# A change to a kernel

A Trainium2 kernel in Tile for eight cores. Each change is traced through the code before it is run; then its result is given, and at the end why.

## The inputs

From the reference program:

~~~python
kernel_name = 'mk_macaron_d1_jaxref_r4_27bbfe'
~~~

The reference program's inputs, by name, type and shape, before any split over the cores:

~~~text
L0_attn_hidden_states: bfloat16 [2, 1024, 512]
L0_attn_Wq: bfloat16 [512, 1024]
L0_attn_Wk: bfloat16 [512, 1024]
L0_attn_Wv: bfloat16 [512, 2048]
L0_attn_Wg: bfloat16 [512, 2048]
L0_attn_Ws: bfloat16 [512, 1024]
L0_attn_Wo: bfloat16 [2048, 512]
L0_attn_g_norm_weight: bfloat16 [128]
L0_ffn_w_router: bfloat16 [2, 512]
L0_ffn_w_fc: bfloat16 [2, 2048, 512]
L0_ffn_w_proj: bfloat16 [2, 512, 2048]
~~~

## The kernel

This version passes the check below.

~~~python
from concourse import mybir
import concourse.bass as bass
F32 = mybir.dt.float32
BF = mybir.dt.bfloat16
AF = mybir.ActivationFunctionType
ALU = mybir.AluOpType
AX = mybir.AxisListType
CORES = ("core_a", "core_b", "hbm")
GROUPS = [list(range(8))]
def input_shard_spec():
    return {
        "L0_attn_hidden_states": ("core_a", ("core_b", "hbm"), None),
        "L0_attn_Wq": (None, CORES),
        "L0_attn_Wk": (None, CORES),
        "L0_attn_Wv": (None, CORES),
        "L0_attn_Wg": (None, CORES),
        "L0_attn_Ws": (None, CORES),
    }
def kernel(tc, ins, outs):
    nc = tc.nc
    PS = bass.MemoryType.PSUM
    x_d = ins["L0_attn_hidden_states"]
    out_d = outs[0]
    with (
        tc.sbuf_pool(name="const", bufs=1) as const,
        tc.sbuf_pool(name="wts", bufs=1) as wts,
        tc.sbuf_pool(name="acts", bufs=1) as acts,
        tc.sbuf_pool(name="small", bufs=3) as small,
    ):
        x_sb = acts.tile([128, 2, 512], BF, name="x_sb")
        nc.scalar.dma_start(out=x_sb[:], in_=x_d[:, :, :].flatten_outer_dims().rearrange("(t p) d -> p t d", p=128))
        wr = const.tile([128, 2, 512], BF, name="wr")
        nc.scalar.dma_start(out=wr[:], in_=ins["L0_ffn_w_router"][:, :].flatten().unsqueeze(0).broadcast_to([128, 1024]).rearrange("p (e d) -> p e d", e=2))
        wfc = [wts.tile([128, 4, 512], BF, name=f"wfc{i}") for i in range(8)]
        wpj = [wts.tile([128, 4, 512], BF, name=f"wpj{i}") for i in range(8)]
        for i in range(8):
            e, s = divmod(i, 4)
            nc.sync.dma_start_transpose(wfc[i][:], ins["L0_ffn_w_fc"][e, s * 512:(s + 1) * 512, :])
            nc.sync.dma_start_transpose(wpj[i][:], ins["L0_ffn_w_proj"][e, :, s * 512:(s + 1) * 512])
        wA = wts.tile([128, 4, 896], BF, name="wA")
        for nm, lo, w in (("Wv", 0, 256), ("Wg", 256, 256), ("Ws", 512, 128), ("Wk", 640, 128), ("Wq", 768, 128)):
            nc.scalar.dma_start(out=wA[:, :, lo:lo + w], in_=ins["L0_attn_" + nm][:, :].rearrange("(k p) c -> p k c", p=128))
        wo = wts.tile([128, 16, 512], BF, name="wo")
        nc.scalar.dma_start(out=wo[:], in_=ins["L0_attn_Wo"][:, :].rearrange("(k p) c -> p k c", p=128))
        gw_b = const.tile([128, 1], BF, name="gw_b")
        nc.scalar.dma_start(out=gw_b[:], in_=ins["L0_attn_g_norm_weight"][:].unsqueeze(1))
        ident = const.tile([128, 128], BF, name="ident")
        ones = const.tile([128, 128], BF, name="ones")
        tri = const.tile([128, 128], BF, name="tri")
        mhalf = const.tile([128, 8], F32, name="mhalf")
        nc.vector.memset(ones[:], 1.0)
        nc.vector.memset(mhalf[:], -0.5)
        nc.gpsimd.affine_select(out=tri[:], in_=ones[:], pattern=[[1, 128]], compare_op=ALU.is_ge, fill=0.0, base=0, channel_multiplier=-1)
        nc.gpsimd.affine_select(out=ident[:], in_=tri[:], pattern=[[-1, 128]], compare_op=ALU.is_ge, fill=0.0, base=0, channel_multiplier=1)
        mask4 = const.tile([128, 4, 128], BF, name="mask4")
        for i in range(4):
            nc.gpsimd.tensor_copy(mask4[:, i, :], tri[:])
        gw = const.tile([128, 1], F32, name="gw")
        nc.vector.tensor_scalar(out=gw[:], in0=gw_b[:], scalar1=0.5, scalar2=None, op0=ALU.mult)
        wdiff = const.tile([128, 512], F32, name="wdiff")
        nc.vector.tensor_sub(wdiff[:], wr[:, 1, :], wr[:, 0, :])
        xf = acts.tile([128, 2, 512], F32, name="xf")
        nc.vector.tensor_copy(xf[:], x_sb[:])
        xnT = acts.tile([128, 4, 256], BF, name="xnT")
        x1 = acts.tile([128, 2, 512], F32, name="x1")
        x2 = acts.tile([128, 2, 512], F32, name="x2")
        def rsqrt(out, in_, n):
            nc.gpsimd.tensor_tensor(out=out, in0=in_, in1=mhalf[:, 0:n], op=ALU.pow)
        def layernorm_T(src, dstT, psum, xn_f32=None):
            for t in range(2):
                st = small.tile([128, 6], F32, name="st")
                mv = small.tile([128, 2], F32, name="mv")
                rs = small.tile([128, 1], F32, name="rs")
                ve = small.tile([128, 1], F32, name="ve")
                xn = small.tile([128, 512], BF, name="xn")
                nc.vector.bn_stats(out=st[:], in_=src[:, t, :])
                nc.vector.bn_aggr(out=mv[:], in_=st[:])
                nc.vector.tensor_scalar(out=ve[:], in0=mv[:, 1:2], scalar1=1e-5, scalar2=None, op0=ALU.add)
                rsqrt(rs[:], ve[:], 1)
                if xn_f32 is not None:
                    nc.vector.tensor_scalar(out=xn_f32[:, t, :], in0=src[:, t, :], scalar1=mv[:, 0:1], scalar2=rs[:], op0=ALU.subtract, op1=ALU.mult)
                nc.vector.tensor_scalar(out=xn[:], in0=src[:, t, :], scalar1=mv[:, 0:1], scalar2=rs[:], op0=ALU.subtract, op1=ALU.mult)
                tp = psum.tile([128, 4, 128], BF, name="tp")
                for k in range(4):
                    nc.tensor.transpose(tp[:, k, :], xn[:, k * 128:(k + 1) * 128], ident[:])
                nc.vector.tensor_copy(dstT[:, :, t * 128:(t + 1) * 128], tp[:])
        def ffn(src, dst):
            with (
                tc.psum_pool(name="ffn_acc", bufs=1) as pacc,
                tc.psum_pool(name="ffn_h", bufs=2) as ph,
                tc.sbuf_pool(name="ffn_sb", bufs=2) as fsb,
                tc.sbuf_pool(name="ffn_one", bufs=1) as f1,
            ):
                xn32 = f1.tile([128, 2, 512], F32, name="xn32")
                with tc.psum_pool(name="ffn_tp", bufs=1) as ptp:
                    layernorm_T(src, xnT, ptp, xn32)
                cf = f1.tile([128, 2, 2], F32, name="cf")
                for t in range(2):
                    junk = fsb.tile([128, 512], F32, name="junk")
                    dl = small.tile([128, 1], F32, name="dl")
                    nc.vector.tensor_tensor_reduce(out=junk[:], in0=xn32[:, t, :], in1=wdiff[:], scale=1.0, scalar=0.0, op0=ALU.mult, op1=ALU.add, accum_out=dl[:])
                    ab = small.tile([128, 1], F32, name="ab")
                    nc.vector.scalar_tensor_tensor(out=ab[:], in0=dl[:], scalar=-1.0, in1=dl[:], op0=ALU.mult, op1=ALU.min)
                    en = small.tile([128, 1], F32, name="en")
                    nc.scalar.activation(en[:], ab[:], AF.Exp)
                    w = small.tile([128, 1], F32, name="w")
                    nc.vector.tensor_scalar(out=w[:], in0=en[:], scalar1=1.0, scalar2=8.0, op0=ALU.add, op1=ALU.mult)
                    nc.vector.reciprocal(w[:], w[:])
                    nc.vector.scalar_tensor_tensor(out=cf[:, t, 1:2], in0=dl[:], scalar=0.0, in1=w[:], op0=ALU.is_gt, op1=ALU.mult)
                    nc.vector.scalar_tensor_tensor(out=cf[:, t, 0:1], in0=dl[:], scalar=0.0, in1=w[:], op0=ALU.is_le, op1=ALU.mult)
                acc = [[pacc.tile([128, 512], F32, name=f"acc{e}{t}") for t in range(2)] for e in range(2)]
                for i in range(8):
                    e, s = divmod(i, 4)
                    a = fsb.tile([128, 4, 256], BF, name="a")
                    for half in range(2):
                        hp = ph.tile([128, 2, 256], F32, name="hp")
                        for m2 in range(2):
                            m = half * 2 + m2
                            for k in range(4):
                                nc.tensor.matmul(hp[:, m2, :], wfc[i][:, k, m * 128:(m + 1) * 128], xnT[:, k, :], start=(k == 0), stop=(k == 3))
                        hl = fsb.tile([128, 2, 256], BF, name="hl")
                        nc.scalar.activation(hl[:], hp[:], AF.Relu)
                        h2 = fsb.tile([128, 2, 256], BF, name="h2")
                        nc.vector.tensor_add(h2[:], hp[:], hl[:])
                        nc.vector.tensor_mul(a[:, half * 2:half * 2 + 2, :], h2[:], h2[:])
                    for t in range(2):
                        for m in range(4):
                            nc.tensor.matmul(acc[e][t][:], a[:, m, t * 128:(t + 1) * 128], wpj[i][:, m, :], start=(s == 0 and m == 0), stop=(s == 3 and m == 3))
                    if s == 3:
                        for t in range(2):
                            base = src if e == 0 else dst
                            nc.vector.scalar_tensor_tensor(out=dst[:, t, :], in0=acc[e][t][:], scalar=cf[:, t, e:e + 1], in1=base[:, t, :], op0=ALU.mult, op1=ALU.add)
        ffn(xf, x1)
        oR = acts.tile([128, 8, 2, 256], BF, name="oR")
        with tc.sbuf_pool(name="att", bufs=1) as att:
            xall = att.tile([128, 8, 4, 256], BF, name="xall")
            with tc.psum_pool(name="ln_tp", bufs=2) as ptp:
                xnT2 = att.tile([128, 4, 256], BF, name="xnT2")
                layernorm_T(x1, xnT2, ptp)
            with tc.collective(replica_groups=GROUPS, shared_outs=[xall[:]], sems=1) as cc:
                (recv,) = cc.sems
                inc = cc.remote_dma_broadcast_einops(xall[:].rearrange("p r k t -> p r (k t)"), xnT2[:].rearrange("p k t -> p (k t)"), remote_sem=recv, repeat="R p f -> S p R f")
                cc.wait_inc(recv, inc, acquire=[xall[:]])
            oT = att.tile([128, 8, 2, 256], BF, name="oT")
            with (
                tc.psum_pool(name="pp", bufs=2) as pp,
                tc.psum_pool(name="pa", bufs=1) as pa,
                tc.psum_pool(name="pst", bufs=1) as pst,
                tc.sbuf_pool(name="w2", bufs=2) as w2,
                tc.sbuf_pool(name="pr", bufs=2) as pr,
            ):
                P = {}
                stp = pst.tile([128, 2, 192], F32, name="stp")
                ecum = att.tile([128, 2, 128], F32, name="ecum")
                bds = [att.tile([128, 2, 2, 192], BF, name=f"bd{i}") for i in range(2)]
                for t_ in bds:
                    nc.gpsimd.memset(t_[:], 0.0)
                def project(cc_):
                    E = pr.tile([128, 2, 2, 128], BF, name="E")
                    ET = pr.tile([128, 2, 2, 128], BF, name="ET")
                    K = pr.tile([128, 2, 2, 128], BF, name="K")
                    V = pr.tile([128, 2, 2, 256], BF, name="V")
                    G = pr.tile([128, 2, 2, 256], BF, name="G")
                    qT = pr.tile([128, 2, 2, 128], BF, name="qT")
                    kT = pr.tile([128, 2, 2, 128], BF, name="kT")
                    P[cc_] = (E, ET, K, V, G, qT, kT)
                    for dst, lo, sc in ((qT, 768, 0.125), (kT, 640, 1.0)):
                        ps = pp.tile([128, 2, 256], F32, name="ps")
                        for b in range(2):
                            for k in range(4):
                                nc.tensor.matmul(ps[:, b, :], wA[:, k, lo:lo + 128], xall[:, b * 4 + cc_, k, :], start=(k == 0), stop=(k == 3))
                        nc.scalar.activation(dst[:].rearrange("p c b t -> p b c t"), ps[:].rearrange("p b (c t) -> p b c t", c=2), AF.Copy, scale=sc)
                    for c2 in range(2):
                        c = c2
                        sk = pp.tile([128, 2, 256], F32, name="ps")
                        for b in range(2):
                            vg = pp.tile([128, 512], F32, name="ps")
                            for k in range(4):
                                nc.tensor.matmul(vg[:], xall[:, b * 4 + cc_, k, c2 * 128:(c2 + 1) * 128], wA[:, k, 0:512], start=(k == 0), stop=(k == 3))
                            for k in range(4):
                                nc.tensor.matmul(sk[:, b, :], xall[:, b * 4 + cc_, k, c2 * 128:(c2 + 1) * 128], wA[:, k, 512:768], start=(k == 0), stop=(k == 3))
                            nc.vector.tensor_copy(V[:, c, b, :], vg[:, 0:256])
                            th = w2.tile([128, 256], F32, name="th")
                            nc.scalar.activation(th[:], vg[:, 256:512], AF.Tanh, scale=0.5)
                            nc.vector.scalar_tensor_tensor(out=G[:, c, b, :], in0=th[:], scalar=1.0, in1=vg[:, 256:512], op0=ALU.add, op1=ALU.mult)
                        sc_ = w2.tile([128, 2, 128], F32, name="sc_")
                        nc.vector.tensor_scalar(out=sc_[:], in0=sk[:, :, 0:128], scalar1=32.0, scalar2=-32.0, op0=ALU.min, op1=ALU.max)
                        nc.scalar.activation(E[:, c, :, :], sc_[:], AF.Exp)
                        nc.vector.tensor_copy(K[:, c, :, :], sk[:, :, 128:256])
                        tp = pa.tile([128, 2, 128], BF, name="tr")
                        for b in range(2):
                            nc.tensor.transpose(tp[:, b, :], E[:, c, b, :], ident[:])
                        nc.vector.tensor_copy(ET[:, c, :, :], tp[:])
                def attend(ci):
                    last = ci == 7
                    E, ET, K, V, G, qT, kT = P[ci // 2]
                    c = ci % 2
                    if ci > 0:
                        sts = bds[ci % 2]
                        nc.scalar.copy(sts[0:64, :, 0, :], stp[0:64, :, :])
                        nc.vector.tensor_copy(sts[64:128, :, 1, :], stp[64:128, :, :])
                        if ci == 1:
                            nc.gpsimd.tensor_copy(ecum[:], E[:, 0, :, :])
                        else:
                            nc.gpsimd.tensor_add(ecum[:], ecum[:], P[(ci - 1) // 2][0][:, (ci - 1) % 2, :, :])
                        ecb = w2.tile([128, 2, 128], BF, name="ecb")
                        nc.gpsimd.tensor_copy(ecb[:], ecum[:])
                    hs = [slice(0, 64), slice(64, 128)]
                    a1 = pa.tile([128, 2, 4, 128], F32, name="am")
                    for b in range(2):
                        for h in range(2):
                            nc.tensor.matmul(a1[:, h, b, :], kT[hs[h], c, b, :], qT[hs[h], c, b, :], start=True, stop=True)
                    a1s = w2.tile([128, 4, 128], BF, name="a1s")
                    nc.vector.tensor_mul(a1s[:].rearrange("p (h b) t -> p h (b t)", h=2), a1[:, :, 0:2, :].rearrange("p h b t -> p h (b t)"), mask4[:].rearrange("p (h b) t -> p h (b t)", h=2))
                    okz = pa.tile([128, 2, 256], F32, name="okz")
                    nc.tensor.matmul(okz[:, 1, :], tri[:], E[:, c, :, :].rearrange("p b f -> p (b f)"), start=True, stop=(ci == 0))
                    if ci > 0:
                        nc.tensor.matmul(okz[:, 1, :], ones[:], ecb[:].rearrange("p b f -> p (b f)"), start=False, stop=True)
                    for b in range(2):
                        if ci > 0:
                            nc.tensor.matmul(okz[:, 0, b * 128:b * 128 + 128], qT[:, c, b, :], sts[:, b, :, 0:64], start=True, stop=False, skip_group_check=True)
                        for h in range(2):
                            dst = okz[:, 0, b * 128 + h * 64:b * 128 + h * 64 + 64]
                            nc.tensor.matmul(dst, a1s[:, 2 * h + b, :], E[:, c, b, hs[h]], start=(ci == 0), stop=True, skip_group_check=True)
                    rz = w2.tile([128, 256], F32, name="rz")
                    nc.vector.reciprocal(rz[:], okz[:, 1, :])
                    ok = w2.tile([128, 4, 64], F32, name="ok")
                    nc.vector.tensor_mul(ok[:].rearrange("p i m -> p (i m)"), okz[:, 0, :], rz[:])
                    mx = small.tile([128, 4], F32, name="mx")
                    nc.vector.tensor_reduce(out=mx[:], in_=ok[:], axis=AX.X, op=ALU.max)
                    nc.vector.tensor_tensor(out=ok[:], in0=ok[:], in1=mx[:].unsqueeze(2).broadcast_to([128, 4, 64]), op=ALU.subtract)
                    ex = w2.tile([128, 4, 64], F32, name="ex")
                    nc.scalar.activation(ex[:], ok[:], AF.Exp)
                    sm = small.tile([128, 4], F32, name="sm")
                    nc.vector.reduce_sum(out=sm[:], in_=ex[:], axis=AX.X)
                    u = w2.tile([128, 2, 128], BF, name="u")
                    nc.gpsimd.tensor_mul(u[:].rearrange("p b f -> p (b f)"), ex[:].rearrange("p i m -> p (i m)"), rz[:])
                    tu = pa.tile([128, 2, 128], BF, name="tr")
                    for b in range(2):
                        nc.tensor.transpose(tu[:, b, :], u[:, b, :], ident[:])
                    uT = w2.tile([128, 2, 128], BF, name="uT")
                    nc.scalar.copy(uT[:], tu[:])
                    a2 = pa.tile([128, 2, 4, 128], F32, name="am")
                    for b in range(2):
                        for h in range(2):
                            nc.tensor.matmul(a2[:, h, b, :], ET[hs[h], c, b, :], uT[hs[h], b, :], start=True, stop=True)
                    a2s = w2.tile([128, 4, 128], BF, name="a2s")
                    nc.vector.tensor_mul(a2s[:].rearrange("p (h b) t -> p h (b t)", h=2), a2[:, :, 0:2, :].rearrange("p h b t -> p h (b t)"), mask4[:].rearrange("p (h b) t -> p h (b t)", h=2))
                    ov = pa.tile([128, 4, 128], F32, name="ov")
                    for b in range(2):
                        if ci > 0:
                            nc.tensor.matmul(ov[:, 2 * b:2 * b + 2, :], uT[:, b, :], sts[:, b, :, 64:192], start=True, stop=False, skip_group_check=True)
                        for h in range(2):
                            nc.tensor.matmul(ov[:, 2 * b + h, :], a2s[:, 2 * h + b, :], V[:, c, b, h * 128:(h + 1) * 128], start=(ci == 0), stop=True, skip_group_check=True)
                    if not last:
                        for b in range(2):
                            for h in range(2):
                                nc.tensor.matmul(stp[hs[h], b, 0:64], K[:, c, b, hs[h]], E[:, c, b, hs[h]], start=(ci == 0 and b == 0), stop=True, skip_group_check=True)
                                nc.tensor.matmul(stp[hs[h], b, 64:192], E[:, c, b, hs[h]], V[:, c, b, h * 128:(h + 1) * 128], start=False, stop=True, skip_group_check=True)
                    sq = w2.tile([128, 4, 128], F32, name="sq")
                    nc.scalar.activation(sq[:], ov[:], AF.Square)
                    ms = small.tile([128, 4], F32, name="ms")
                    nc.vector.reduce_sum(out=ms[:], in_=sq[:], axis=AX.X)
                    s2 = small.tile([128, 4], F32, name="s2")
                    nc.vector.scalar_tensor_tensor(out=s2[:], in0=sm[:], scalar=1e-5, in1=sm[:], op0=ALU.mult, op1=ALU.mult)
                    nc.vector.scalar_tensor_tensor(out=s2[:], in0=ms[:], scalar=1.0 / 128, in1=s2[:], op0=ALU.mult, op1=ALU.add)
                    f = small.tile([128, 4], F32, name="f")
                    rsqrt(f[:], s2[:], 4)
                    on = w2.tile([128, 4, 128], BF, name="on")
                    for i in range(4):
                        nc.vector.scalar_tensor_tensor(out=on[:, i, :], in0=ov[:, i, :], scalar=f[:, i:i + 1], in1=G[:, c, i // 2, (i % 2) * 128:(i % 2 + 1) * 128], op0=ALU.mult, op1=ALU.mult)
                    to = pa.tile([128, 4, 128], BF, name="tr")
                    for i in range(4):
                        nc.tensor.transpose(to[:, i, :], on[:, i, :], ident[:])
                    for b in range(2):
                        nc.scalar.activation(oT[:, b * 4 + ci // 2, :, c * 128:(c + 1) * 128], to[:, 2 * b:2 * b + 2, :], AF.Copy, scale=gw[:])
                project(0)
                for cc_ in range(4):
                    if cc_ < 3:
                        project(cc_ + 1)
                    attend(2 * cc_)
                    attend(2 * cc_ + 1)
            with tc.collective(replica_groups=GROUPS, shared_outs=[oR[:]], sems=1) as cc:
                (recv,) = cc.sems
                inc = cc.remote_dma_broadcast_einops(oR[:].rearrange("p r h t -> p r (h t)"), oT[:].rearrange("p s h t -> p s (h t)"), remote_sem=recv, rearrange="R p S f -> S p R f")
                cc.wait_inc(recv, inc, acquire=[oR[:]])
        with tc.psum_pool(name="pwo", bufs=1) as pwo:
            for t in range(2):
                po = pwo.tile([128, 512], F32, name=f"po{t}")
                for f in range(16):
                    nc.tensor.matmul(po[:], oR[:, f // 2, f % 2, t * 128:(t + 1) * 128], wo[:, f, :], start=(f == 0), stop=(f == 15))
                nc.vector.tensor_add(x2[:, t, :], x1[:, t, :], po[:])
        y = acts.tile([128, 2, 512], F32, name="y")
        ffn(x2, y)
        with tc.sbuf_pool(name="fin", bufs=1) as fin:
            yb = fin.tile([128, 2, 512], BF, name="yb")
            nc.vector.tensor_copy(yb[:], y[:])
            every = fin.tile([128, 8, 2, 512], BF, name="every")
            with tc.collective(replica_groups=GROUPS, shared_outs=[every[:]], sems=1) as cc:
                (recv,) = cc.sems
                inc = cc.remote_dma_broadcast_einops(every[:].rearrange("p r t d -> p r (t d)"), yb[:].rearrange("p t d -> p (t d)"), remote_sem=recv, repeat="R p f -> S p R f")
                cc.wait_inc(recv, inc, acquire=[every[:]])
            nc.sync.dma_start(out=out_d[:, :, :].flatten_outer_dims().rearrange("(r t p) d -> p r t d", r=8, p=128), in_=every[:])
~~~

## The check

Each version is built for the chip and then run in the instruction-level simulator with its race detector on. The run must end, and the outputs must be finite and agree with the reference within bounds. A version can fail by a data race, a semaphore race, a deadlock, NaN or inf, wrong values, a read of memory that it has not written, or a refusal by the build. The simulator fills memory that was never written with NaN and refuses most reads of bytes that still belong to an earlier tile. Tile gives a tile its slot at its first write; tiles of one tag take their slots in the order in which the code first writes them, while other ready work may be reordered; a deadlock over slots is found when the kernel is built.

## Change 1, to the kernel above

~~~diff
--- before.py
+++ after.py
@@ -31,19 +31,18 @@
         nc.scalar.dma_start(out=x_sb[:], in_=x_d[:, :, :].flatten_outer_dims().rearrange("(t p) d -> p t d", p=128))
         wr = const.tile([128, 2, 512], BF, name="wr")
         nc.scalar.dma_start(out=wr[:], in_=ins["L0_ffn_w_router"][:, :].flatten().unsqueeze(0).broadcast_to([128, 1024]).rearrange("p (e d) -> p e d", e=2))
-        wfc = [wts.tile([128, 4, 512], BF, name=f"wfc{i}") for i in range(8)]
-        wpj = [wts.tile([128, 4, 512], BF, name=f"wpj{i}") for i in range(8)]
-        for i in range(8):
-            e, s = divmod(i, 4)
-            nc.sync.dma_start_transpose(wfc[i][:], ins["L0_ffn_w_fc"][e, s * 512:(s + 1) * 512, :])
-            nc.sync.dma_start_transpose(wpj[i][:], ins["L0_ffn_w_proj"][e, :, s * 512:(s + 1) * 512])
-        wA = wts.tile([128, 4, 896], BF, name="wA")
-        for nm, lo, w in (("Wv", 0, 256), ("Wg", 256, 256), ("Ws", 512, 128), ("Wk", 640, 128), ("Wq", 768, 128)):
-            nc.scalar.dma_start(out=wA[:, :, lo:lo + w], in_=ins["L0_attn_" + nm][:, :].rearrange("(k p) c -> p k c", p=128))
-        wo = wts.tile([128, 16, 512], BF, name="wo")
-        nc.scalar.dma_start(out=wo[:], in_=ins["L0_attn_Wo"][:, :].rearrange("(k p) c -> p k c", p=128))
+        wfc = [wts.tile([128, 4, 2048], BF, name=f"wfc{e}") for e in range(2)]
+        wpj = [wts.tile([128, 16, 512], BF, name=f"wpj{e}") for e in range(2)]
+        for e, lo, n in ((0, 0, 512), (0, 512, 512), (0, 1024, 1024), (1, 0, 1024), (1, 1024, 512), (1, 1536, 512)):
+            nc.sync.dma_start_transpose(wfc[e][:, :, lo:lo + n], ins["L0_ffn_w_fc"][e, lo:lo + n, :])
+            nc.sync.dma_start_transpose(wpj[e][:, lo // 128:(lo + n) // 128, :], ins["L0_ffn_w_proj"][e, :, lo:lo + n])
         gw_b = const.tile([128, 1], BF, name="gw_b")
         nc.scalar.dma_start(out=gw_b[:], in_=ins["L0_attn_g_norm_weight"][:].unsqueeze(1))
+        wA = wts.tile([128, 4, 896], BF, name="wA")
+        for nm, lo, w in (("Ws", 512, 128), ("Wq", 768, 128), ("Wk", 640, 128), ("Wv", 0, 256), ("Wg", 256, 256)):
+            nc.sync.dma_start(out=wA[:, :, lo:lo + w], in_=ins["L0_attn_" + nm][:, :].rearrange("(k p) c -> p k c", p=128))
+        wo = wts.tile([128, 16, 512], BF, name="wo")
+        nc.sync.dma_start(out=wo[:], in_=ins["L0_attn_Wo"][:, :].rearrange("(k p) c -> p k c", p=128))
         ident = const.tile([128, 128], BF, name="ident")
         ones = const.tile([128, 128], BF, name="ones")
         tri = const.tile([128, 128], BF, name="tri")
@@ -117,7 +116,7 @@
                         for m2 in range(2):
                             m = half * 2 + m2
                             for k in range(4):
-                                nc.tensor.matmul(hp[:, m2, :], wfc[i][:, k, m * 128:(m + 1) * 128], xnT[:, k, :], start=(k == 0), stop=(k == 3))
+                                nc.tensor.matmul(hp[:, m2, :], wfc[e][:, k, (s * 4 + m) * 128:(s * 4 + m + 1) * 128], xnT[:, k, :], start=(k == 0), stop=(k == 3))
                         hl = fsb.tile([128, 2, 256], BF, name="hl")
                         nc.scalar.activation(hl[:], hp[:], AF.Relu)
                         h2 = fsb.tile([128, 2, 256], BF, name="h2")
@@ -125,125 +124,148 @@
                         nc.vector.tensor_mul(a[:, half * 2:half * 2 + 2, :], h2[:], h2[:])
                     for t in range(2):
                         for m in range(4):
-                            nc.tensor.matmul(acc[e][t][:], a[:, m, t * 128:(t + 1) * 128], wpj[i][:, m, :], start=(s == 0 and m == 0), stop=(s == 3 and m == 3))
+                            nc.tensor.matmul(acc[e][t][:], a[:, m, t * 128:(t + 1) * 128], wpj[e][:, s * 4 + m, :], start=(s == 0 and m == 0), stop=(s == 3 and m == 3))
                     if s == 3:
                         for t in range(2):
                             base = src if e == 0 else dst
                             nc.vector.scalar_tensor_tensor(out=dst[:, t, :], in0=acc[e][t][:], scalar=cf[:, t, e:e + 1], in1=base[:, t, :], op0=ALU.mult, op1=ALU.add)
-        ffn(xf, x1)
-        oR = acts.tile([128, 8, 2, 256], BF, name="oR")
-        with tc.sbuf_pool(name="att", bufs=1) as att:
-            xall = att.tile([128, 8, 4, 256], BF, name="xall")
-            with tc.psum_pool(name="ln_tp", bufs=2) as ptp:
-                xnT2 = att.tile([128, 4, 256], BF, name="xnT2")
-                layernorm_T(x1, xnT2, ptp)
-            with tc.collective(replica_groups=GROUPS, shared_outs=[xall[:]], sems=1) as cc:
-                (recv,) = cc.sems
-                inc = cc.remote_dma_broadcast_einops(xall[:].rearrange("p r k t -> p r (k t)"), xnT2[:].rearrange("p k t -> p (k t)"), remote_sem=recv, repeat="R p f -> S p R f")
-                cc.wait_inc(recv, inc, acquire=[xall[:]])
-            oT = att.tile([128, 8, 2, 256], BF, name="oT")
+        def attention(att, xall, oT):
+            hs = [slice(0, 64), slice(64, 128)]
+            E = att.tile([128, 8, 2, 128], BF, name="E")
+            ET = att.tile([128, 8, 2, 128], BF, name="ET")
+            rz = att.tile([128, 8, 256], F32, name="rz")
+            rzb = att.tile([128, 8, 256], BF, name="rzb")
+            def xtile(c, b, k):
+                o = (c % 2) * 128
+                return xall[:, b * 4 + c // 2, k, o:o + 128]
+            with (
+                tc.psum_pool(name="ps_s", bufs=2) as ps_s,
+                tc.psum_pool(name="ps_z", bufs=4) as ps_z,
+                tc.psum_pool(name="ps_t", bufs=2) as ps_t,
+                tc.sbuf_pool(name="w1", bufs=2) as w1,
+            ):
+                ecum = [att.tile([128, 256], F32, name=f"ecum{i}") for i in range(2)]
+                zs = []
+                for c2 in range(4):
+                    sp = ps_s.tile([128, 2, 2, 128], F32, name="sp")
+                    for c in (2 * c2, 2 * c2 + 1):
+                        for b in range(2):
+                            for k in range(4):
+                                nc.tensor.matmul(sp[:, c % 2, b, :], xtile(c, b, k), wA[:, k, 512:640], start=(k == 0), stop=(k == 3))
+                    sc_ = w1.tile([128, 512], F32, name="sc_")
+                    nc.vector.tensor_scalar(out=sc_[:], in0=sp[:].rearrange("p c b f -> p (c b f)"), scalar1=32.0, scalar2=-32.0, op0=ALU.min, op1=ALU.max)
+                    nc.scalar.activation(E[:, 2 * c2:2 * c2 + 2, :, :].rearrange("p c b f -> p (c b f)"), sc_[:], AF.Exp)
+                    zp = ps_z.tile([128, 2, 256], F32, name="zp")
+                    zs.append(zp)
+                    for c in (2 * c2, 2 * c2 + 1):
+                        Ec = E[:, c, :, :].rearrange("p b f -> p (b f)")
+                        nc.tensor.matmul(zp[:, c % 2, :], tri[:], Ec, start=True, stop=(c == 0))
+                        if c > 0:
+                            Ep = E[:, c - 1, :, :].rearrange("p b f -> p (b f)")
+                            eb = w1.tile([128, 256], BF, name="eb")
+                            if c == 1:
+                                nc.vector.tensor_copy(ecum[1][:], Ep)
+                                eb_ap = Ep
+                            else:
+                                nc.vector.tensor_add(ecum[c % 2][:], ecum[(c - 1) % 2][:], Ep)
+                                nc.vector.tensor_copy(eb[:], ecum[c % 2][:])
+                                eb_ap = eb[:]
+                            nc.tensor.matmul(zp[:, c % 2, :], ones[:], eb_ap, start=False, stop=True)
+                        tp = ps_t.tile([128, 2, 128], BF, name="tpE")
+                        for b in range(2):
+                            nc.tensor.transpose(tp[:, b, :], E[:, c, b, :], ident[:])
+                        nc.vector.tensor_copy(ET[:, c, :, :], tp[:])
+                lz = att.tile([128, 8, 256], F32, name="lz")
+                for c2 in range(4):
+                    nc.scalar.activation(lz[:, 2 * c2:2 * c2 + 2, :], zs[c2][:], AF.Ln)
+                for c2 in range(4):
+                    last_ln = nc.scalar.activation(rz[:, 2 * c2:2 * c2 + 2, :], lz[:, 2 * c2:2 * c2 + 2, :], AF.Exp, scale=-1.0)
+                    nc.gpsimd.tensor_copy(rzb[:, 2 * c2:2 * c2 + 2, :], rz[:, 2 * c2:2 * c2 + 2, :])
             with (
                 tc.psum_pool(name="pp", bufs=2) as pp,
                 tc.psum_pool(name="pa", bufs=1) as pa,
-                tc.psum_pool(name="pst", bufs=1) as pst,
                 tc.sbuf_pool(name="w2", bufs=2) as w2,
                 tc.sbuf_pool(name="pr", bufs=2) as pr,
             ):
                 P = {}
-                stp = pst.tile([128, 2, 192], F32, name="stp")
-                ecum = att.tile([128, 2, 128], F32, name="ecum")
+                stp = pa.tile([128, 2, 192], F32, name="stp")
                 bds = [att.tile([128, 2, 2, 192], BF, name=f"bd{i}") for i in range(2)]
                 for t_ in bds:
                     nc.gpsimd.memset(t_[:], 0.0)
-                def project(cc_):
-                    E = pr.tile([128, 2, 2, 128], BF, name="E")
-                    ET = pr.tile([128, 2, 2, 128], BF, name="ET")
+                def project(c2):
                     K = pr.tile([128, 2, 2, 128], BF, name="K")
                     V = pr.tile([128, 2, 2, 256], BF, name="V")
                     G = pr.tile([128, 2, 2, 256], BF, name="G")
                     qT = pr.tile([128, 2, 2, 128], BF, name="qT")
                     kT = pr.tile([128, 2, 2, 128], BF, name="kT")
-                    P[cc_] = (E, ET, K, V, G, qT, kT)
+                    P[c2] = (K, V, G, qT, kT)
                     for dst, lo, sc in ((qT, 768, 0.125), (kT, 640, 1.0)):
                         ps = pp.tile([128, 2, 256], F32, name="ps")
                         for b in range(2):
                             for k in range(4):
-                                nc.tensor.matmul(ps[:, b, :], wA[:, k, lo:lo + 128], xall[:, b * 4 + cc_, k, :], start=(k == 0), stop=(k == 3))
+                                nc.tensor.matmul(ps[:, b, :], wA[:, k, lo:lo + 128], xall[:, b * 4 + c2, k, :], start=(k == 0), stop=(k == 3))
                         nc.scalar.activation(dst[:].rearrange("p c b t -> p b c t"), ps[:].rearrange("p b (c t) -> p b c t", c=2), AF.Copy, scale=sc)
-                    for c2 in range(2):
-                        c = c2
-                        sk = pp.tile([128, 2, 256], F32, name="ps")
-                        for b in range(2):
-                            vg = pp.tile([128, 512], F32, name="ps")
-                            for k in range(4):
-                                nc.tensor.matmul(vg[:], xall[:, b * 4 + cc_, k, c2 * 128:(c2 + 1) * 128], wA[:, k, 0:512], start=(k == 0), stop=(k == 3))
-                            for k in range(4):
-                                nc.tensor.matmul(sk[:, b, :], xall[:, b * 4 + cc_, k, c2 * 128:(c2 + 1) * 128], wA[:, k, 512:768], start=(k == 0), stop=(k == 3))
-                            nc.vector.tensor_copy(V[:, c, b, :], vg[:, 0:256])
-                            th = w2.tile([128, 256], F32, name="th")
-                            nc.scalar.activation(th[:], vg[:, 256:512], AF.Tanh, scale=0.5)
-                            nc.vector.scalar_tensor_tensor(out=G[:, c, b, :], in0=th[:], scalar=1.0, in1=vg[:, 256:512], op0=ALU.add, op1=ALU.mult)
-                        sc_ = w2.tile([128, 2, 128], F32, name="sc_")
-                        nc.vector.tensor_scalar(out=sc_[:], in0=sk[:, :, 0:128], scalar1=32.0, scalar2=-32.0, op0=ALU.min, op1=ALU.max)
-                        nc.scalar.activation(E[:, c, :, :], sc_[:], AF.Exp)
-                        nc.vector.tensor_copy(K[:, c, :, :], sk[:, :, 128:256])
-                        tp = pa.tile([128, 2, 128], BF, name="tr")
-                        for b in range(2):
-                            nc.tensor.transpose(tp[:, b, :], E[:, c, b, :], ident[:])
-                        nc.vector.tensor_copy(ET[:, c, :, :], tp[:])
+                    for c in range(2):
+                        tk = pa.tile([128, 2, 128], BF, name="tr")
+                        for b in range(2):
+                            nc.tensor.transpose(tk[:, b, :], kT[:, c, b, :], ident[:])
+                        nc.vector.tensor_copy(K[:, c, :, :], tk[:])
+                        for half in range(2):
+                            ps = pp.tile([128, 2, 256], F32, name="ps")
+                            for b in range(2):
+                                for k in range(4):
+                                    nc.tensor.matmul(ps[:, b, :], xtile(2 * c2 + c, b, k), wA[:, k, half * 256:half * 256 + 256], start=(k == 0), stop=(k == 3))
+                            if half == 0:
+                                nc.scalar.copy(V[:, c, :, :], ps[:])
+                            else:
+                                th = w2.tile([128, 2, 256], BF, name="th")
+                                nc.scalar.activation(th[:], ps[:], AF.Tanh, scale=0.5)
+                                nc.vector.scalar_tensor_tensor(out=G[:, c, :, :], in0=th[:], scalar=1.0, in1=ps[:], op0=ALU.add, op1=ALU.mult)
                 def attend(ci):
                     last = ci == 7
-                    E, ET, K, V, G, qT, kT = P[ci // 2]
+                    K, V, G, qT, kT = P[ci // 2]
                     c = ci % 2
                     if ci > 0:
                         sts = bds[ci % 2]
                         nc.scalar.copy(sts[0:64, :, 0, :], stp[0:64, :, :])
-                        nc.vector.tensor_copy(sts[64:128, :, 1, :], stp[64:128, :, :])
-                        if ci == 1:
-                            nc.gpsimd.tensor_copy(ecum[:], E[:, 0, :, :])
-                        else:
-                            nc.gpsimd.tensor_add(ecum[:], ecum[:], P[(ci - 1) // 2][0][:, (ci - 1) % 2, :, :])
-                        ecb = w2.tile([128, 2, 128], BF, name="ecb")
-                        nc.gpsimd.tensor_copy(ecb[:], ecum[:])
-                    hs = [slice(0, 64), slice(64, 128)]
+                        nc.scalar.copy(sts[64:128, :, 1, :], stp[64:128, :, :])
+                    if not last:
+                        for b in range(2):
+                            for h in range(2):
+                                nc.tensor.matmul(stp[hs[h], b, 0:64], K[:, c, b, hs[h]], E[:, ci, b, hs[h]], start=(ci == 0 and b == 0), stop=True, skip_group_check=True)
+                                nc.tensor.matmul(stp[hs[h], b, 64:192], E[:, ci, b, hs[h]], V[:, c, b, h * 128:(h + 1) * 128], start=False, stop=True, skip_group_check=True)
                     a1 = pa.tile([128, 2, 4, 128], F32, name="am")
                     for b in range(2):
                         for h in range(2):
                             nc.tensor.matmul(a1[:, h, b, :], kT[hs[h], c, b, :], qT[hs[h], c, b, :], start=True, stop=True)
                     a1s = w2.tile([128, 4, 128], BF, name="a1s")
                     nc.vector.tensor_mul(a1s[:].rearrange("p (h b) t -> p h (b t)", h=2), a1[:, :, 0:2, :].rearrange("p h b t -> p h (b t)"), mask4[:].rearrange("p (h b) t -> p h (b t)", h=2))
-                    okz = pa.tile([128, 2, 256], F32, name="okz")
-                    nc.tensor.matmul(okz[:, 1, :], tri[:], E[:, c, :, :].rearrange("p b f -> p (b f)"), start=True, stop=(ci == 0))
-                    if ci > 0:
-                        nc.tensor.matmul(okz[:, 1, :], ones[:], ecb[:].rearrange("p b f -> p (b f)"), start=False, stop=True)
+                    okp = pa.tile([128, 256], F32, name="okp")
                     for b in range(2):
                         if ci > 0:
-                            nc.tensor.matmul(okz[:, 0, b * 128:b * 128 + 128], qT[:, c, b, :], sts[:, b, :, 0:64], start=True, stop=False, skip_group_check=True)
+                            nc.tensor.matmul(okp[:, b * 128:b * 128 + 128], qT[:, c, b, :], sts[:, b, :, 0:64], start=True, stop=False, skip_group_check=True)
                         for h in range(2):
-                            dst = okz[:, 0, b * 128 + h * 64:b * 128 + h * 64 + 64]
-                            nc.tensor.matmul(dst, a1s[:, 2 * h + b, :], E[:, c, b, hs[h]], start=(ci == 0), stop=True, skip_group_check=True)
-                    rz = w2.tile([128, 256], F32, name="rz")
-                    nc.vector.reciprocal(rz[:], okz[:, 1, :])
+                            nc.tensor.matmul(okp[:, b * 128 + h * 64:b * 128 + h * 64 + 64], a1s[:, 2 * h + b, :], E[:, ci, b, hs[h]], start=(ci == 0), stop=True, skip_group_check=True)
                     ok = w2.tile([128, 4, 64], F32, name="ok")
-                    nc.vector.tensor_mul(ok[:].rearrange("p i m -> p (i m)"), okz[:, 0, :], rz[:])
+                    nc.vector.tensor_mul(ok[:].rearrange("p i m -> p (i m)"), okp[:], rz[:, ci, :])
                     mx = small.tile([128, 4], F32, name="mx")
                     nc.vector.tensor_reduce(out=mx[:], in_=ok[:], axis=AX.X, op=ALU.max)
                     nc.vector.tensor_tensor(out=ok[:], in0=ok[:], in1=mx[:].unsqueeze(2).broadcast_to([128, 4, 64]), op=ALU.subtract)
-                    ex = w2.tile([128, 4, 64], F32, name="ex")
+                    ex = w2.tile([128, 4, 64], BF, name="ex")
                     nc.scalar.activation(ex[:], ok[:], AF.Exp)
+                    u = w2.tile([128, 2, 128], BF, name="u")
+                    nc.vector.tensor_mul(u[:].rearrange("p b f -> p (b f)"), ex[:].rearrange("p i m -> p (i m)"), rzb[:, ci, :])
                     sm = small.tile([128, 4], F32, name="sm")
                     nc.vector.reduce_sum(out=sm[:], in_=ex[:], axis=AX.X)
-                    u = w2.tile([128, 2, 128], BF, name="u")
-                    nc.gpsimd.tensor_mul(u[:].rearrange("p b f -> p (b f)"), ex[:].rearrange("p i m -> p (i m)"), rz[:])
                     tu = pa.tile([128, 2, 128], BF, name="tr")
                     for b in range(2):
                         nc.tensor.transpose(tu[:, b, :], u[:, b, :], ident[:])
                     uT = w2.tile([128, 2, 128], BF, name="uT")
-                    nc.scalar.copy(uT[:], tu[:])
+                    nc.vector.tensor_copy(uT[:], tu[:])
                     a2 = pa.tile([128, 2, 4, 128], F32, name="am")
                     for b in range(2):
                         for h in range(2):
-                            nc.tensor.matmul(a2[:, h, b, :], ET[hs[h], c, b, :], uT[hs[h], b, :], start=True, stop=True)
+                            nc.tensor.matmul(a2[:, h, b, :], ET[hs[h], ci, b, :], uT[hs[h], b, :], start=True, stop=True)
                     a2s = w2.tile([128, 4, 128], BF, name="a2s")
                     nc.vector.tensor_mul(a2s[:].rearrange("p (h b) t -> p h (b t)", h=2), a2[:, :, 0:2, :].rearrange("p h b t -> p h (b t)"), mask4[:].rearrange("p (h b) t -> p h (b t)", h=2))
                     ov = pa.tile([128, 4, 128], F32, name="ov")
@@ -252,52 +274,53 @@
                             nc.tensor.matmul(ov[:, 2 * b:2 * b + 2, :], uT[:, b, :], sts[:, b, :, 64:192], start=True, stop=False, skip_group_check=True)
                         for h in range(2):
                             nc.tensor.matmul(ov[:, 2 * b + h, :], a2s[:, 2 * h + b, :], V[:, c, b, h * 128:(h + 1) * 128], start=(ci == 0), stop=True, skip_group_check=True)
-                    if not last:
-                        for b in range(2):
-                            for h in range(2):
-                                nc.tensor.matmul(stp[hs[h], b, 0:64], K[:, c, b, hs[h]], E[:, c, b, hs[h]], start=(ci == 0 and b == 0), stop=True, skip_group_check=True)
-                                nc.tensor.matmul(stp[hs[h], b, 64:192], E[:, c, b, hs[h]], V[:, c, b, h * 128:(h + 1) * 128], start=False, stop=True, skip_group_check=True)
-                    sq = w2.tile([128, 4, 128], F32, name="sq")
-                    nc.scalar.activation(sq[:], ov[:], AF.Square)
                     ms = small.tile([128, 4], F32, name="ms")
-                    nc.vector.reduce_sum(out=ms[:], in_=sq[:], axis=AX.X)
+                    sq = w2.tile([128, 128], BF, name="sq")
+                    for i in range(4):
+                        nc.scalar.activation(sq[:], ov[:, i, :], AF.Square, accum_out=ms[:, i:i + 1])
+                    og = w2.tile([128, 4, 128], BF, name="og")
+                    nc.vector.tensor_mul(og[:].rearrange("p i v -> p (i v)"), ov[:].rearrange("p i v -> p (i v)"), G[:, c, :, :].rearrange("p b f -> p (b f)"))
                     s2 = small.tile([128, 4], F32, name="s2")
                     nc.vector.scalar_tensor_tensor(out=s2[:], in0=sm[:], scalar=1e-5, in1=sm[:], op0=ALU.mult, op1=ALU.mult)
                     nc.vector.scalar_tensor_tensor(out=s2[:], in0=ms[:], scalar=1.0 / 128, in1=s2[:], op0=ALU.mult, op1=ALU.add)
                     f = small.tile([128, 4], F32, name="f")
                     rsqrt(f[:], s2[:], 4)
                     on = w2.tile([128, 4, 128], BF, name="on")
+                    nc.gpsimd.tensor_tensor(out=on[:], in0=og[:], in1=f[:].unsqueeze(2).broadcast_to([128, 4, 128]), op=ALU.mult)
+                    to = pa.tile([128, 2, 2, 128], BF, name="tr")
                     for i in range(4):
-                        nc.vector.scalar_tensor_tensor(out=on[:, i, :], in0=ov[:, i, :], scalar=f[:, i:i + 1], in1=G[:, c, i // 2, (i % 2) * 128:(i % 2 + 1) * 128], op0=ALU.mult, op1=ALU.mult)
-                    to = pa.tile([128, 4, 128], BF, name="tr")
-                    for i in range(4):
-                        nc.tensor.transpose(to[:, i, :], on[:, i, :], ident[:])
-                    for b in range(2):
-                        nc.scalar.activation(oT[:, b * 4 + ci // 2, :, c * 128:(c + 1) * 128], to[:, 2 * b:2 * b + 2, :], AF.Copy, scale=gw[:])
+                        nc.tensor.transpose(to[:, i // 2, i % 2, :], on[:, i, :], ident[:])
+                    nc.scalar.activation(oT[:].rearrange("p (b s) h t -> p b s h t", b=2)[:, :, ci // 2, :, c * 128:(c + 1) * 128], to[:], AF.Copy, scale=gw[:])
                 project(0)
-                for cc_ in range(4):
-                    if cc_ < 3:
-                        project(cc_ + 1)
-                    attend(2 * cc_)
-                    attend(2 * cc_ + 1)
-            with tc.collective(replica_groups=GROUPS, shared_outs=[oR[:]], sems=1) as cc:
-                (recv,) = cc.sems
-                inc = cc.remote_dma_broadcast_einops(oR[:].rearrange("p r h t -> p r (h t)"), oT[:].rearrange("p s h t -> p s (h t)"), remote_sem=recv, rearrange="R p S f -> S p R f")
-                cc.wait_inc(recv, inc, acquire=[oR[:]])
-        with tc.psum_pool(name="pwo", bufs=1) as pwo:
-            for t in range(2):
-                po = pwo.tile([128, 512], F32, name=f"po{t}")
-                for f in range(16):
-                    nc.tensor.matmul(po[:], oR[:, f // 2, f % 2, t * 128:(t + 1) * 128], wo[:, f, :], start=(f == 0), stop=(f == 15))
-                nc.vector.tensor_add(x2[:, t, :], x1[:, t, :], po[:])
-        y = acts.tile([128, 2, 512], F32, name="y")
-        ffn(x2, y)
-        with tc.sbuf_pool(name="fin", bufs=1) as fin:
-            yb = fin.tile([128, 2, 512], BF, name="yb")
-            nc.vector.tensor_copy(yb[:], y[:])
-            every = fin.tile([128, 8, 2, 512], BF, name="every")
-            with tc.collective(replica_groups=GROUPS, shared_outs=[every[:]], sems=1) as cc:
-                (recv,) = cc.sems
-                inc = cc.remote_dma_broadcast_einops(every[:].rearrange("p r t d -> p r (t d)"), yb[:].rearrange("p t d -> p (t d)"), remote_sem=recv, repeat="R p f -> S p R f")
-                cc.wait_inc(recv, inc, acquire=[every[:]])
-            nc.sync.dma_start(out=out_d[:, :, :].flatten_outer_dims().rearrange("(r t p) d -> p r t d", r=8, p=128), in_=every[:])
+                for c2 in range(4):
+                    if c2 < 3:
+                        project(c2 + 1)
+                    attend(2 * c2)
+                    attend(2 * c2 + 1)
+        def body(cc, xall, oR, every):
+            ffn(xf, x1)
+            with tc.sbuf_pool(name="att", bufs=1) as att:
+                with tc.psum_pool(name="ln_tp", bufs=2) as ptp:
+                    layernorm_T(x1, xnT, ptp)
+                inc = cc.remote_dma_broadcast_einops(xall[:].rearrange("p r k t -> p r (k t)"), xnT[:].rearrange("p k t -> p (k t)"), remote_sem=cc.sems[0], repeat="R p f -> S p R f")
+                cc.wait_inc(cc.sems[0], inc, acquire=[xall[:]])
+                oT = att.tile([128, 8, 2, 256], BF, name="oT")
+                attention(att, xall, oT)
+                inc = cc.remote_dma_broadcast_einops(oR[:].rearrange("p r h t -> p r (h t)"), oT[:].rearrange("p s h t -> p s (h t)"), remote_sem=cc.sems[1], rearrange="R p S f -> S p R f")
+                cc.wait_inc(cc.sems[1], inc, acquire=[oR[:]])
+            with tc.psum_pool(name="pwo", bufs=1) as pwo:
+                for t in range(2):
+                    po = pwo.tile([128, 512], F32, name=f"po{t}")
+                    for f in range(16):
+                        nc.tensor.matmul(po[:], oR[:, f // 2, f % 2, t * 128:(t + 1) * 128], wo[:, f, :], start=(f == 0), stop=(f == 15))
+                    nc.vector.tensor_add(x2[:, t, :], x1[:, t, :], po[:])
+            y = acts.tile([128, 2, 512], BF, name="y")
+            ffn(x2, y)
+            inc = cc.remote_dma_broadcast_einops(xall[:].rearrange("p r k t -> p r (k t)"), y[:].rearrange("p t d -> p (t d)"), remote_sem=cc.sems[2], repeat="R p f -> S p R f")
+            cc.wait_inc(cc.sems[2], inc, acquire=[xall[:]])
+        xall = acts.tile([128, 8, 4, 256], BF, name="xall")
+        oR = acts.tile([128, 8, 2, 256], BF, name="oR")
+        every = xall[:].rearrange("p r k t -> p r (k t)").rearrange("p r (t d) -> p r t d", t=2)
+        with tc.collective(replica_groups=GROUPS, shared_outs=[xall[:], oR[:]], sems=3) as cc:
+            body(cc, xall, oR, every)
+        nc.sync.dma_start(out=out_d[:, :, :].flatten_outer_dims().rearrange("(r t p) d -> p r t d", r=8, p=128), in_=every)
~~~

### Trace

1. The hunks, in order.
 - Weights: `wfc`, `wpj` become two tiles each, filled by six pairs of transposes on sync. `wA` and `wo` loads move to sync.
 - FFN: the indices become `wfc[e][:, k, (s*4+m)*128...]` and `wpj[e][:, s*4+m, :]`.
 - Attention, first phase: new `E`, `ET`, `rz`, `rzb`, `lz`, and an `ecum` pair in `att`; PSUM pools `ps_s`, `ps_z`, `ps_t`; pool `w1`; reciprocal by Ln and Exp.
 - Attention, second phase: `project` gets K by transpose, `attend` updates `stp` early, `okp` replaces `okz`, and `og`, `sq`, `on` and `to` change.
 - - Exchanges: one collective with three semaphores; `xall` moves to `acts`; `xnT` replaces `xnT2`; `y` is BF; `every` is a view of `xall`.

2. Weights. Do the ranges cover every column? For e=0: 0–512, 512–1024, 1024–2048. For e=1: 0–1024, 1024–1536, 1536–2048. A projection range of 1024 fills 8 of the 16 chunks. At i=0 the reads are columns 0–511 and chunks 0–3; at i=5 (e=1, s=1) columns 512–1023 and chunks 4–7; at i=7 columns 1536–2047 and chunks 12–15. All are written. `wA` still receives 128+128+128+256+256 = 896 columns. All transposes are on sync, so there is one transposing stream. Closed.

3. PSUM. FFN uses 4+2+1 = 7 banks. Phase one: `sp` is 2·2·128·4 = 2048 bytes, two slots; `zp` is 2048 bytes, four slots; `tpE` two slots: 8 banks. Phase two: `ps` 2, `stp` 1, `tr` 1, `am` 4096 bytes = 2, `okp` 1, `ov` 1: 8 banks. Both fit exactly.

4. Denominators. At c=0 only `tri` contributes. At c=1 `ecum[1]=E0` and the second operand is E0. At c=2 `ecum[0]=ecum[1]+E1`; at c=3 `ecum[1]=ecum[0]+E2`; at c=7 `ecum[1]` holds E0..E6. Correct. Does the odd chunk's `start=True` destroy the even half of the bank? The Trainium skill's PSUM page says the flag clears the bits, not the data, over the bank. The even group has had its `ones` matmul by then in code order, and Tile keeps queue order for two TensorE writes to one bank. The data stays for Ln. Each Z is a sum of positive exponentials, at most about 1024·e^32 ≈ 8e16, so Ln and Exp stay finite. The four `zp` tiles stay live in four slots, so no slot cycle arises. At c=1 `eb` is created but neither written nor read, so no unwritten bytes are used.

5. `project`. `kT` holds features by tokens, so its transpose is K as tokens by features, in BF both ways. V is columns 0–255 and G is (tanh(x/2)+1)·x from columns 256–511, as before. `tr` has one slot, in the order tk, tk, then tu and to of the attends. project(2) follows attend(1), the last reader of project(0)'s slots. No later write of a one-slot tag is needed by an earlier one. No slot deadlock.

6. State. At ci=0 each half's first matmul clears its quadrants, then the other columns overwrite. At ci=1 `sts` copies the state of chunk 0, then chunk 1 is added; at ci=7 it copies chunks 0–6 and no update follows. Moving the update up keeps the copy first: the PE write follows two ACT reads of the same `stp`, a tracked dependency. `okp` at ci>0 starts b=0 with the state matmul, adds two heads, then starts b=1; the first half is finished by then. Correct.

7. Remaining attend operands. `on` on GpSimd reads `og` and `f`, both SBUF; `og` has one PSUM input; `uT` is copied by VectorE; `sq` is ACT-only and `ms` columns are F32 accumulators, each written by its own activation. `to` indexes b, h, and the output view selects rank b·4+ci//2. Shapes agree at [128, 2, 2, 128]. Closed.

8. Reuse of `xall`. Can a fast peer's third broadcast land while this core still projects from `xall`? The peer's `y` needs `x2`, which needs `oR` acquired on `cc.sems[1]`, including this core's `oT`. This core's `oT` depends on every Q, K, V, G and score product, hence on all `xall` reads. The three waits use separate semaphores, so increments cannot be confused. `xnT` is rewritten in the second FFN only after peers' `oT` has arrived, and each peer computed that from the received `xnT`. Ordered.

9. SBUF space. The growth is large, so bytes per partition, with small tiles padded to 32:
 - const: 2048 + 32 + 768 + 32 + 1024 + 32 + 2048 = 5984.
 - wts: 32768 + 32768 + 7168 + 16384 = 89088.
 - acts: `x_sb` 2048, `xf` 4096, `xnT` 2048, `x1` 4096, `x2` 4096, `xall` 16384, `oR` 8192, `y` 2048 = 43008.
 - small: (1024 + 13·32)·3 = 4320.
 - att: E 4096, ET 4096, rz 8192, rzb 4096, ecum 2048, lz 8192, bds 3072, oT 8192 = 41984.
 - w2: (th 1024, a1s 1024, ok 1024, ex 512, u 512, uT 512, a2s 1024, sq 256, og 1024, on 1024 = 7936)·2 = 15872.
 - pr: (1024 + 2048 + 2048 + 1024 + 1024 = 7168)·2 = 14336.
 The sum in phase two is 214592.

10. The limit. The Trainium skill's SBUF page gives 224 KiB less 16 KiB of descriptor scratch, about 208 KiB = 212992 bytes. The sum is 1600 bytes above it. `w1` (5120 bytes) is closed by then and is not counted. The same sum for the passing code: const 5984, wts 89088, small 4320, acts 28672, att 30720, w2 23552, pr 18432 = 200768, which fits, so the counting agrees with a kernel that builds.

11. Can anything counted be absent? `lz` is dead in phase two, but its tag belongs to `att`, which is open until after the second exchange. `y` is requested after `att` closes; without it the total is 212544, inside by a few hundred bytes. If a pool has one region for its whole life, `y` counts and the build lacks space. That treatment of a late tag is not printed.

12. Weighing. Steps 2 to 8 find values, order, PSUM and semaphores sound; the riskiest access, the third broadcast into `xall`, closes through `oR`'s acquire. The fault met first would be at build: the open pools in phase two ask for 214592 bytes against about 208 KiB. The margin is small and rests on `y` being counted with `acts`, so the forecast is a refusal for space, with moderate confidence.

Verdict before the run: the build refuses it (chance of passing: 42 in 100).

### Result

The version was refused by the build.

~~~text
ValueError: Not enough space for pool "pr" with 14 kb per partition, max_allocated=0 in MemoryType.SB. There was 12.28125 kb per partition left
Pool allocated at kernel.py:213
~~~

## Trying a fix

Steps 9 to 11 found this fault: `pr` asks for 14 KB and 12.28125 KB is left, so 1760 bytes are missing. `lz` holds 8192 bytes of `att` after its last read. Moving it to `w1`, closed before `w2` and `pr` open, supplies them.

~~~diff
--- before.py
+++ after.py
@@ -176,5 +176,5 @@
                             nc.tensor.transpose(tp[:, b, :], E[:, c, b, :], ident[:])
                         nc.vector.tensor_copy(ET[:, c, :, :], tp[:])
-                lz = att.tile([128, 8, 256], F32, name="lz")
+                lz = w1.tile([128, 8, 256], F32, name="lz")
                 for c2 in range(4):
                     nc.scalar.activation(lz[:, 2 * c2:2 * c2 + 2, :], zs[c2][:], AF.Ln)
~~~

`att` shrinks by 8192 bytes against a shortage of 1760, so `pr` fits with 6432 to spare. With two slots `lz` adds 16384 bytes to `w1`, making 21504, below the 36640 free in phase one. `w2` then reuses those bytes after the last Exp, a tracked order. What remains is a second fault that the refusal hid: the never-written `eb` at c=1, BF rounding of `ex`, `rzb` and `y`, or the third broadcast. These look sound. Chance of passing: 77 in 100.

The patched version passed the check.

The run confirms that the space suffices and that no second fault stops the check; the patched version was not run on a chip. The patch cures the fault: Ln and Exp compute the same F32 values. It gives up the separation of `lz` from later tiles: `w2` and `pr` tiles placed on its bytes must wait for the Exps. A one-slot pool for `lz`, closed with `w1`, would also do.

## Why change 1 failed

A pool reserves the bytes of its tags for as long as it is open, so a tile that is dead still counts beside every pool opened later; the message and the passing run bear this out. The limit comes from the Trainium skill's SBUF page. Before the change no `lz` existed, and step 10's total for that code, 200768, left about 12,000 bytes below the limit.

On a chip. The build refuses this version, so no program exists and nothing reaches a chip.

The trace in hindsight. The forecast was right, by the right cause. Steps 9 and 10 decided it. Step 10's "1600 bytes above it" is the right difference between its printed sum and 212992, but the build's own shortfall is larger: 14336 − 12576 = 1760. Step 9's "The sum in phase two is 214592" recounts correctly from the printed tiles, but lies 160 bytes under the 214752 that the message implies at that limit; the printed code does not explain the difference. Step 11's doubt over `y` is likely settled: without it the build would have had room unless some 2 KiB were unaccounted for. Step 11 named `lz` as dead but still reserved, the tile that the patched version moves. Step 4's "The even group has had its `ones` matmul by then" is false for the first `zp` tile: its even half is c=0, which has only the `tri` matmul, as that step says earlier. That half is finished all the same, so the step's conclusion stands.

To carry over. When a change adds or enlarges tiles in pools that are open together, add up every pool open at the tightest phase, with tiles that are already dead and tiles of still-open pools that are requested later.
